# A change to a kernel

A Trainium2 kernel in raw Bass. Each change is traced through the code before it is run; then its result is given, and at the end why.

## The inputs

The reference program's inputs, by name, type and shape:

~~~text
L0_attn_hidden_states: float32 [4, 256, 512]
L0_attn_w_q_down: float32 [512, 192]
L0_attn_w_q_up_nope: float32 [192, 4096]
L0_attn_w_q_up_rope: float32 [192, 2048]
L0_attn_w_kv_down: float32 [512, 64]
L0_attn_w_k_rope: float32 [512, 64]
L0_attn_w_uk: float32 [4096, 64]
L0_attn_w_uv: float32 [4096, 64]
L0_attn_w_out: float32 [4096, 512]
L0_ffn_qweight_gu: uint32 [64, 2752]
L0_ffn_qzeros_gu: uint32 [4, 344]
L0_ffn_scales_gu: float32 [4, 2752]
L0_ffn_g_idx_gu: int32 [512]
L0_ffn_qweight_down: uint32 [172, 512]
L0_ffn_qzeros_down: uint32 [10, 64]
L0_ffn_scales_down: float32 [10, 512]
L0_ffn_g_idx_down: int32 [1376]
L1_attn_w_q: float32 [512, 4096]
L1_attn_w_k: float32 [512, 1024]
L1_attn_w_v: float32 [512, 1024]
L1_attn_w_o: float32 [4096, 512]
L1_attn_w_lq: float32 [512, 128]
L1_attn_w_lk: float32 [128, 4096]
L1_attn_w_lv: float32 [512, 4096]
L1_attn_w_lo: float32 [4096, 512]
L1_ffn_w1: float32 [1376, 512]
L1_ffn_w2: float32 [1376, 512]
L1_ffn_w3: float32 [512, 1376]
~~~

## The kernel

This version passes the check below. Parts that the changes do not touch are left out, as marked.

~~~python
from contextlib import ExitStack
import numpy as np
import concourse.bass as bass
from concourse import mybir
F32 = mybir.dt.float32
R32 = mybir.dt.float32r
U32 = mybir.dt.uint32
I32 = mybir.dt.int32
ALU = mybir.AluOpType
ACT = mybir.ActivationFunctionType
AX_XY = mybir.AxisListType.XY
P = 128
BATCH, SEQ, D = 4, 256, 512
TOK = BATCH * SEQ
TT = TOK // P
KT = D // P
HALF = 512
GROUPS, PER = 8, 4
# ... lines 19 to 22 left out
FT = 11
EPS = 1e-5
# ... lines 25 to 34 left out
def wait(eng, sem, value):
    if isinstance(value, int) and value <= 0:
        return
    eng.wait_ge(sem, value)
def hold(eng, passed, *waits):
    for sem, value in waits:
        wait(eng, sem, value)
    if any(not isinstance(value, int) for _, value in waits):
        eng.sem_inc(passed, 1)
# ... lines 44 to 48 left out
class Pair:
    def __init__(self, ctx, nc, name, shape):
        self.hi = ctx.enter_context(nc.sbuf_tensor(name + "_hi", shape, R32))
# ... lines 52 to 144 stand in the diff
        raw = ctx.enter_context(nc.sbuf_tensor("lq_raw", [P, KT, P], F32))
        W = Pair(ctx, nc, "lq_w", [P, KT, P])
        landed, w_hi, w_ready = sem("landed"), sem("w_hi"), sem("w_ready")
        multiplied, hi_done, lo_done = sem("multiplied"), sem("hi_done"), sem("lo_done")
        block = ctx.enter_context(nc.Block())
        @block.sync
        def _(sp):
            sp.dma_start(raw[:, :, :], w_lq.rearrange("(k p) m -> p k m", p=P)).then_inc(landed, 16)
        @block.vector
        def _(dve):
            dve.wait_ge(landed, 16)
            dve.tensor_copy(W.hi[:, :, :], raw[:, :, :]).then_inc(w_hi, 1)
            dve.wait_ge(w_hi, 1)
            dve.tensor_tensor(W.lo[:, :, :], raw[:, :, :], W.hi[:, :, :].bitcast(F32), ALU.subtract)\
               .then_inc(w_ready, 1)
            for h in range(2):
                dve.wait_ge(hi_done, h + 1)
                at = slice(h * HALF, (h + 1) * HALF)
                dve.tensor_tensor(LQ.lo[:, at], banks[h][:, :], LQ.hi[:, at].bitcast(F32), ALU.subtract)\
                   .then_inc(lo_done, 1)
        @block.scalar
        def _(act):
            for h in range(2):
                act.wait_ge(multiplied, h + 1)
                act.activation(LQ.hi[:, h * HALF:(h + 1) * HALF], banks[h][:, :], ACT.Copy)\
                   .then_inc(hi_done, 1)
        @block.tensor
        def _(pe):
            pe.wait_ge(w_ready, 1)
            for h in range(2):
                for k in range(KT):
                    last = product(pe, banks[h][:, :], W[:, k, :], XT[:, k, h * HALF:(h + 1) * HALF],
                                   k == 0, k == KT - 1)
                last.then_inc(multiplied, 1)
def latent_block(nc, XT, CQ, KC, CV, banks, w_down, cos_d, sin_d):
    N = QL + LAT + ROPE
    with ExitStack() as ctx:
        sb = lambda n, s, d: ctx.enter_context(nc.sbuf_tensor("l_" + n, s, d))
        sem = lambda n: ctx.enter_context(nc.semaphore("l_" + n))
# ... lines 184 to 186 left out
        W = Pair(ctx, nc, "l_w", [P, KT, N])
        landed, w_hi, w_ready = sem("landed"), sem("w_hi"), sem("w_ready")
        multiplied, hi_done, lo_done = sem("multiplied"), sem("hi_done"), sem("lo_done")
# ... lines 190 to 192 left out
        block = ctx.enter_context(nc.Block())
        @block.sync
        def _(sp):
            for d, s in ((raw[:, :, :], w_down.rearrange("(k p) m -> p k m", p=P)), (cos[:, :], cos_d),
                         (sin[:, :], sin_d)):
                sp.dma_start(d, s).then_inc(landed, 16)
        @block.vector
        def _(dve):
# ... lines 201 to 218 left out
            for u, (_, h, rows) in enumerate(units):
                dve.wait_ge(hi_done, u + 1)
                at = slice(h * HALF, (h + 1) * HALF)
                hi, lo = (dst[u // 2]((c, k), at) for c, k in ((CQ.hi, KC.hi), (CQ.lo, KC.lo)))
                src = banks[u][0:rows, :] if u < 4 else straight[:, h, :]
                dve.tensor_tensor(lo, src, hi.bitcast(F32), ALU.subtract)
            dve.wait_ge(hi_done, 7)
# ... lines 226 to 231 left out
        def _(act):
            for u, (_, h, rows) in enumerate(units):
                at = slice(h * HALF, (h + 1) * HALF)
                hi = dst[u // 2]((CQ.hi, KC.hi), at)
                if u < 4:
                    act.wait_ge(multiplied, u + 1)
                else:
                    act.wait_ge(rotated, h + 1)
                act.activation(hi, banks[u][0:rows, :] if u < 4 else straight[:, h, :], ACT.Copy)\
                   .then_inc(hi_done, 1)
            act.wait_ge(multiplied, 7)
            act.activation(CV.hi[:, :, LAT:2 * LAT], banks[6][:, :].rearrange("p (t r) -> p t r", t=TT), ACT.Copy)\
               .then_inc(hi_done, 1)
        @block.tensor
        def _(pe):
            pe.wait_ge(w_ready, 1)
            for u, (at, h, rows) in enumerate(units):
                for k in range(KT):
                    last = product(pe, banks[u][0:rows, :], W[:, k, at:at + rows],
                                   XT[:, k, h * HALF:(h + 1) * HALF], k == 0, k == KT - 1)
                last.then_inc(multiplied, 1)
            for t in range(TT):
                for k in range(KT):
                    last = product(pe, banks[6][:, t * LAT:(t + 1) * LAT], XT[:, k, t * P:(t + 1) * P],
                                   W[:, k, QL:QL + LAT], k == 0, k == KT - 1)
            last.then_inc(multiplied, 1)
L0_GROUPS, PAIRS = 4, 4
# ... lines 259 to 269 left out
def l0_step_units(n, last):
# ... lines 271 to 273 left out
    if n < PAIRS:
# ... lines 275 to 277 left out
    return out
def l0_units(first, last):
    out = [("W", i, 0) for i in range(PAIRS)] + [("A", 0), ("A", 1)] if first else []
# ... lines 281 to 287 stand in the diff
        sem = lambda n: ctx.enter_context(nc.semaphore("a0_" + n))
        pair = lambda n, s: Pair(ctx, nc, "a0_" + n, s)
        raw = sb("raw", [P, 2, 768], F32)
        WN = pair("wn", [P, 2, NP, QL + LAT])
        QW = pair("qw", [P, PAIRS, NP, 2, P])
        WOUT = pair("wout", [P, 2, NP, D])
        WUV = pair("wuv", [P, 2, 3, LAT])
        BH = pair("bh", [P, PAIRS, D])
# ... lines 296 to 299 left out
        mask = sb("mask", [P, P], F32)
        mask_r, ident_r = sb("mask_r", [P, P], R32), sb("ident_r", [P, P], R32)
        straight, crossed = sb("straight", [P, 2, HALF], F32), sb("crossed", [P, 2, HALF], F32)
        probs = sb("probs", [P, 2, NP * 3 * P], F32)
# ... lines 304 to 307 left out
        tables, tables_round, blank = sem("tables"), sem("tables_round"), sem("blank")
# ... lines 309 to 315 left out
        shared, scaled, turned = sem("shared"), sem("scaled"), sem("turned")
        pt_hi, pt_lo, applied, ot_hi, ot_lo = (sem("pt_hi"), sem("pt_lo"), sem("applied"), sem("ot_hi"),
                                               sem("ot_lo"))
        outputted, out_free = sem("outputted"), sem("out_free")
# ... lines 320 to 330 left out
            odd = 0 if first else n0
            names = lists(first, last)
            return {x: base + i for i, x in enumerate(names)}, {x: odd + i for i, x in enumerate(names)}
# ... lines 334 to 340 stand in the diff
            i = name[1]
            if name[0] == "W":
# ... lines 343 to 345 left out
        block = ctx.enter_context(nc.Block())
        @block.sync
        def _(sp):
            sp.dma_start(cos[:, :], cos_d).then_inc(tables, 16)
            sp.dma_start(sin[:, :], sin_d).then_inc(tables, 16)
            sp.dma_start(mask[:, :], mask_d).then_inc(tables, 16)
            def body(g, first, last):
                at, place = span("pieces", first, last, g)
                for _, name in l0_pieces(first, last):
                    kind, i, h, ahead = name
                    slot = place[name] % 2
                    wait(sp, split, at[name] - 1)
                    if kind == "NR":
                        src = w_nr[bass.ds(PAIRS * (g + ahead) + i, 1)]
                    else:
                        src = w_ou[bass.ds(NP * PAIRS * (g + ahead) + NP * i + h, 1)]
                    n = src.shape[-1]
                    sp.dma_start(raw[:, slot, 0:n], src.rearrange("a p n -> (a p) n")).then_inc(landed[slot], 16)
            groups(sp, body)
        @block.gpsimd
        def _(pool):
            def body(g, first, last):
# ... lines 368 to 370 left out
                def split_piece(name):
# ... lines 372 to 385 left out
                    for c, (cell, col, n) in enumerate(cells):
# ... lines 387 to 390 left out
                        pool.tensor_scalar(hi, src, 1.0, 1.0, ALU.mult, ALU.mult).then_inc(split_hi, 1)
                    for c, (cell, col, n) in enumerate(cells):
                        hi, lo = cell((WN.hi, QW.hi, WOUT.hi, WUV.hi)), cell((WN.lo, QW.lo, WOUT.lo, WUV.lo))
# ... lines 394 to 431 left out
        def _(act):
            def body(g, first, last):
                roped, roped_place = span("roped", first, last, g)
                number, place = span("units", first, last, g)
                def rope_high(name):
                    src = straight[:, roped_place[name] % 2, :].rearrange("p (a s) -> p a s", a=NP)
                    act.wait_ge(rope_sum, roped[name] + 1)
                    act.activation(Q.hi[:, name[1] % 2, :, :], src, ACT.Copy).then_inc(rope_hi, 1)
# ... lines 440 to 458 left out
                def probs_high(n, a):
                    act.wait_ge(turned, NP * (L0_STEPS * g + n) + a + 1)
                    if a == 0:
                        wait(act, applied, L0_STEPS * g + n)
                    act.activation(PT.hi[:, 3 * a * P:3 * (a + 1) * P], TURN[:, 0:3 * P], ACT.Copy).then_inc(pt_hi, 1)
                def out_high(n):
                    act.wait_ge(applied, L0_STEPS * g + n + 1)
                    wait(act, outputted, L0_STEPS * g + n - 1)
                    act.activation(OT.hi[:, n % 2, :], AV[:, 0:SEQ], ACT.Copy).then_inc(ot_hi, 1)
                if first:
                    for name in l0_units(True, False)[0:PAIRS + 2]:
# ... lines 470 to 480 left out
                        unit_high(name)
                if last:
# ... lines 483 to 489 stand in the diff
        def _(pe):
            pe.wait_ge(tables_round, 2)
            def body(g, first, last):
# ... lines 493 to 546 left out
                def turn(n, a):
# ... lines 548 to 552 left out
                    last_.then_inc(turned, 1)
# ... lines 554 to 606 left out
        def _(dve):
            dve.memset(crossed[0:LAT, :, :], 0.0)
            dve.memset(WUV.hi[:, :, 1, :].bitcast(F32), 0.0)
            dve.memset(WUV.lo[:, :, 1, :].bitcast(F32), 0.0).then_inc(blank, 1)
            dve.wait_ge(tables, 48)
            dve.tensor_copy(mask_r[:, :], mask[:, :]).then_inc(tables_round, 1)
            dve.tensor_copy(ident_r[:, :], ident[:, :]).then_inc(tables_round, 1)
            def body(g, first, last):
# ... lines 615 to 617 left out
                def rotate(name):
# ... lines 619 to 626 left out
                    dve.tensor_tensor(two(crossed[mid:P, slot, :]), two(bank[LAT:mid, :]), wide(sin[LAT:mid, :]),
                                      ALU.mult).then_inc(rope_crossed, 1)
# ... lines 629 to 644 left out
                def shares(n):
                    dve.wait_ge(exped, NC * (L0_STEPS * g + n + 1))
                    dve.reciprocal(share[:, n % 2, :], total[:, n % 2, :]).then_inc(shared, 1)
                def probs_low(n, a):
                    at = slice(3 * a * P, 3 * (a + 1) * P)
                    dve.wait_ge(pt_hi, NP * (L0_STEPS * g + n) + a + 1)
                    dve.tensor_tensor(PT.lo[:, at], TURN[:, 0:3 * P], PT.hi[:, at].bitcast(F32), ALU.subtract)\
                       .then_inc(pt_lo, 1)
# ... lines 653 to 656 left out
                def add_output(n):
                    b = n % L0_STEPS // PAIRS
                    dve.wait_ge(outputted, L0_STEPS * g + n + 1)
                    for t in range(2):
                        dve.tensor_tensor(X[:, 2 * b + t, :], OUT[t][:, :], X[:, 2 * b + t, :], ALU.add)\
                           .then_inc(out_free, 1)
                if first:
                    for name in l0_units(True, False)[0:PAIRS + 2]:
                        rotate(name) if name[0] == "A" else plain_low(name)
                for n in range(L0_STEPS):
                    units = l0_step_units(n, last)
                    peaks(n)
                    for name in units:
# ... lines 670 to 696 stand in the diff
             (3, ("WO", 2, 1)), (4, ("WO", 3, 0)), (4, ("WO", 3, 1))]
L1_AHEAD = [(11, ("QL", 0)), (12, ("VK", 0)), (12, ("VK", 1)), (13, ("VK", 2)), (13, ("VK", 3)), (14, ("QL", 1)),
# ... lines 699 to 726 left out
def code_on_act():
    out = []
    for i, step in enumerate(CODE_STEP):
        mates = [x for x, other in enumerate(CODE_STEP) if other == step]
# ... lines 731 to 737 stand in the diff
        sb = lambda n, s, d: ctx.enter_context(nc.sbuf_tensor("a1_" + n, s, d))
        sem = lambda n: ctx.enter_context(nc.semaphore("a1_" + n))
# ... lines 740 to 743 left out
        WO = pair("wo", [P, PER, 2, D])
        QK = pair("qk", [P, 6, SEQ])
        VL = pair("vl", [P, 2, 2, VLW])
# ... lines 747 to 757 stand in the diff
        nf_acc, nf_term = sb("nf_acc", [P, 2, LARGEST], F32), sb("nf_term", [P, CODE_RING, LARGEST], F32)
        nf_top, nf_safe, nf_inv = sb("nf_top", [P, 2, 9], F32), sb("nf_safe", [P, 9], F32), sb("nf_inv", [P, 9], F32)
# ... lines 760 to 763 left out
        tables, tables_round = sem("tables"), sem("tables_round")
# ... lines 765 to 771 left out
        shared, scaled, turned = sem("shared"), sem("scaled"), sem("turned")
        pt_hi, pt_lo, applied, ot_hi, ot_lo = (sem("pt_hi"), sem("pt_lo"), sem("applied"), sem("ot_hi"),
                                               sem("ot_lo"))
        outputted, out_free = sem("outputted"), sem("out_free")
# ... lines 776 to 789 left out
            names = lists(first, last)
            return {x: base + i for i, x in enumerate(names)}, {x: odd + i for i, x in enumerate(names)}
# ... lines 792 to 798 stand in the diff
            return b % 2 == 0
        def query_slot(n):
            return 4 + n % 2
        def key_slots(n):
            b, late = n // PER, n % 2
            if keys_first(b):
                return slice(0, 3, 2) if late else slice(0, 2)
            return slice(2, 4) if late else slice(1, 4, 2)
# ... lines 807 to 810 left out
        def rope_width(name):
            return HALF if name[0] == "A" else SEQ
# ... lines 813 to 824 left out
        block = ctx.enter_context(nc.Block())
        @block.sync
# ... lines 827 to 833 stand in the diff
                def load(name):
                    kind, i, ahead = name[0], name[1], name[-1]
                    slot = place[name] % 2
                    wait(sp, split, at[name] - 1)
                    if kind == "WO":
                        src = w_o[bass.ds(PER * g + i, 1), :, name[2] * D:(name[2] + 1) * D]
                    else:
                        src = (w_ql if kind == "QL" else w_vk)[bass.ds(PER * (g + ahead) + i, 1)]
                    n = src.shape[-1]
                    sp.dma_start(raw[:, slot, 0:n], src.rearrange("a p n -> (a p) n")).then_inc(landed[slot], 16)
                def code_load(q):
                    col, n = code_cols(q % PER)
                    hold(sp, passed["sp"], (nf_unit_done, PER * g + q))
                    sp.dma_start(nf_raw[:, 0:n], w_nf[bass.ds(g + q // PER, 1), :, col:col + n]
# ... lines 848 to 863 left out
                if first:
                    col, n = code_cols(0)
                    sp.dma_start(nf_raw[:, 0:n], w_nf[0, :, col:col + n]).then_inc(nf_landed, 16)
# ... lines 867 to 873 left out
            for stored in nf_stored:
                sp.wait_ge(stored, 16 * HEADS // 2)
        @block.gpsimd
        def _(pool):
            def body(g, first, last):
# ... lines 879 to 881 left out
                def split_piece(name):
# ... lines 883 to 886 left out
                    W = {"QL": WQL, "VK": WVK, "WO": WO}[kind]
                    hi, lo = cell(W.hi), cell(W.lo)
# ... lines 889 to 896 left out
                    pool.tensor_scalar(hi, src, 1.0, 1.0, ALU.mult, ALU.mult).then_inc(split_hi, 1)
# ... lines 898 to 939 left out
        def _(act):
            def body(g, first, last):
                roped, roped_place = span("roped", first, last, g)
                number, place = span("units", first, last, g)
                def rope_high(name):
# ... lines 945 to 948 left out
                    act.activation(rope_cell(name, QK.hi), src, ACT.Copy).then_inc(rope_hi, 1)
# ... lines 950 to 967 left out
                def probs_high(n, a):
                    act.wait_ge(turned, NP * (STEPS * g + n) + a + 1)
                    if a == 0:
                        wait(act, applied, STEPS * g + n)
                    act.activation(PT.hi[:, 3 * a * P:3 * (a + 1) * P], TURN[:, 0:3 * P], ACT.Copy).then_inc(pt_hi, 1)
# ... lines 973 to 992 left out
                if first:
                    act.wait_ge(tables, 64)
# ... lines 995 to 1007 left out
                        unit_high(name)
                if last:
# ... lines 1010 to 1016 stand in the diff
        def _(pe):
            pe.wait_ge(tables_round, 2)
            def body(g, first, last):
# ... lines 1020 to 1022 left out
                def piece_ready(kind, i, ahead=0, part=()):
                    name = (kind, i, *part, ahead)
# ... lines 1025 to 1072 left out
                def turn(n, a):
# ... lines 1074 to 1078 left out
                    last_.then_inc(turned, 1)
# ... lines 1080 to 1095 left out
                def output(n):
                    b, j = divmod(n % STEPS, PER)
                    pe.wait_ge(ot_lo, STEPS * g + n + 1)
                    if j == 0:
                        wait(pe, out_free, 2 * (BATCH * g + n // PER))
# ... lines 1101 to 1133 left out
                    output(STEPS - 1)
            groups(pe, body)
# ... lines 1136 to 1142 stand in the diff
                roped, roped_place = span("roped", first, last, g)
                plain, _ = span("plain", first, last, g)
                def rotate(name):
# ... lines 1146 to 1152 left out
                    dve.tensor_tensor(two(row), two(bank[:, 0:n]), cos[:, 0:s, :], ALU.mult)
                    wait(dve, rope_sum, r)
                    dve.tensor_tensor(two(crossed[0:64, 0:n]), two(bank[64:P, 0:n]), sin[64:P, 0:s, :], ALU.mult)
# ... lines 1156 to 1158 left out
                    dve.tensor_tensor(row, row, crossed[:, 0:n], ALU.add).then_inc(rope_sum, 1)
                def plain_low(name):
                    dve.wait_ge(v_hi, plain[name] + 1)
                    dve.tensor_tensor(plain_cell(name, VL.lo), ring[place[name] % 2][:, 0:VLW // 2],
                                      plain_cell(name, VL.hi).bitcast(F32), ALU.subtract).then_inc(ring_free, 1)
# ... lines 1164 to 1172 left out
                def shares(n):
                    dve.wait_ge(exped, NC * (STEPS * g + n + 1))
                    dve.reciprocal(share[:, n % 2, :], total[:, n % 2, :]).then_inc(shared, 1)
                def probs_low(n, a):
                    at = slice(3 * a * P, 3 * (a + 1) * P)
                    dve.wait_ge(pt_hi, NP * (STEPS * g + n) + a + 1)
                    dve.tensor_tensor(PT.lo[:, at], TURN[:, 0:3 * P], PT.hi[:, at].bitcast(F32), ALU.subtract)\
                       .then_inc(pt_lo, 1)
                def out_low(n):
                    dve.wait_ge(ot_hi, STEPS * g + n + 1)
                    dve.tensor_tensor(OT.lo[:, n % 2, :, :], AV[:, :].rearrange("p (a s) -> p a s", a=NP),
                                      OT.hi[:, n % 2, :, :].bitcast(F32), ALU.subtract).then_inc(ot_lo, 1)
                def add_output(n):
                    b = n % STEPS // PER
                    dve.wait_ge(outputted, STEPS * g + n + 1)
                    for t in range(2):
                        dve.tensor_tensor(X[:, 2 * b + t, :], OUT[t][:, :], X[:, 2 * b + t, :], ALU.add)\
                           .then_inc(out_free, 1)
# ... lines 1191 to 1197 left out
                def code_start(q):
# ... lines 1199 to 1208 left out
                    dve.scalar_tensor_tensor(out=nf_safe[:, 0:m], in0=top, scalar=0.0, in1=top, op0=ALU.is_equal,
                                             op1=ALU.add).then_inc(nf_measured, 1)
                    dve.wait_ge(nf_measured, 3 * piece + 2)
                    dve.reciprocal(nf_inv[:, 0:m], nf_safe[:, 0:m]).then_inc(nf_measured, 1)
                    dve.wait_ge(nf_measured, 3 * piece + 3)
                    dve.tensor_tensor(cut(nf_unit), cut(nf_raw), nf_inv[:, 0:m].unsqueeze(2).to_broadcast([P, m, BLK]),
                                      ALU.mult).then_inc(nf_unit_done, 1)
                    dve.wait_ge(nf_unit_done, piece + 1)
                def codes(n):
# ... lines 1218 to 1221 left out
                    for i, step in enumerate(CODE_STEP):
# ... lines 1223 to 1229 left out
                        dve.tensor_scalar(nf_term[:, i % CODE_RING, 0:w], nf_unit[:, 0:w], -BOUNDS[k], JUMPS[k],
                                          ALU.is_ge, ALU.mult).then_inc(nf_terms, 1)
                if first:
                    for name in l1_units(True, False)[0:5]:
                        unit_low(name)
                for n in range(STEPS):
# ... lines 1236 to 1245 stand in the diff
                    if not (first and n < 1):
# ... lines 1247 to 1269 stand in the diff
        W = Pair(ctx, nc, tag + "w", [P, 2, 3, 512])
        H = Pair(ctx, nc, tag + "h", [P, 2, HALF])
        act_gate = sb("act_gate", [P, 2, HALF], F32)
        hidden = sb("hidden", [P, 2, HALF], F32)
# ... lines 1274 to 1276 left out
        h_hi, h_lo, downed, added = sem("h_hi"), sem("h_lo"), sem("downed"), sem("added")
        HT = TT // 2
        UNITS = 2 * FT
        block = ctx.enter_context(nc.Block())
        def cells(u, i):
            m, s = u % FT, u % 2
            if i < 2:
                src = WGU[:, :, i * FT * P + m * P:i * FT * P + (m + 1) * P]
                hi, lo = (x[:, s, i, :].rearrange("p (k f) -> p k f", k=KT) for x in (W.hi, W.lo))
            else:
                src, hi, lo = WD[:, m, :], W.hi[:, s, i, :], W.lo[:, s, i, :]
            return src, hi, lo
        @block.gpsimd
        def _(pool):
            def split_low(u, i):
                if u >= UNITS:
                    return
                src, hi, lo = cells(u, i)
                pool.wait_ge(part_hi[i], u + 1)
                pool.tensor_tensor(lo, src, hi.bitcast(F32), ALU.subtract).then_inc(part_lo[i], 1)
            for u, i in ((0, 0), (0, 1), (1, 0), (1, 1), (0, 2)):
                split_low(u, i)
            for u in range(UNITS):
                split_low(u + 2, 0)
                split_low(u + 2, 1)
                split_low(u + 1, 2)
        @block.scalar
        def _(act):
            def split_high(u, i):
                if u >= UNITS:
                    return
                src, hi, _ = cells(u, i)
                wait(act, (gated, upped, downed)[i], u - 1)
                act.activation(hi, src, ACT.Copy).then_inc(part_hi[i], 1)
            for u, i in ((0, 0), (0, 1), (1, 0), (1, 1), (0, 2)):
                split_high(u, i)
            for u in range(UNITS):
                act.wait_ge(gated, u + 1)
                wait(act, product_done, u - 1)
                act.activation(act_gate[:, u % 2, :], banks[2 * (u % 2)][:, :], ACT.Silu).then_inc(silued, 1)
                split_high(u + 2, 0)
                act.wait_ge(product_done, u + 1)
                wait(act, downed, u - 1)
# ... lines 1320 to 1332 stand in the diff
                dve.wait_ge(downed, FT * (h + 1))
                for t in range(HT):
                    at = h * HT + t
                    dve.tensor_tensor(X[:, at, :], banks[4 + t][:, :], X[:, at, :], ALU.add).then_inc(added, 1)
            for u in range(UNITS):
# ... lines 1338 to 1340 left out
                dve.tensor_tensor(hidden[:, u % 2, :], banks[2 * (u % 2) + 1][:, :], act_gate[:, u % 2, :], ALU.mult)\
                   .then_inc(product_done, 1)
                dve.wait_ge(h_hi, u + 1)
                dve.tensor_tensor(H.lo[:, u % 2, :], hidden[:, u % 2, :], H.hi[:, u % 2, :].bitcast(F32),
# ... lines 1345 to 1356 stand in the diff
            def down(u):
                m, h = u % FT, u // FT
                pe.wait_ge(part_lo[2], u + 1)
                pe.wait_ge(h_lo, u + 1)
                if m == 0:
                    wait(pe, added, HT * h)
                for t in range(HT):
                    last = product(pe, banks[4 + t][:, :], H[:, u % 2, t * P:(t + 1) * P], W[:, u % 2, 2, :],
                                   m == 0, m == FT - 1)
                last.then_inc(downed, 1)
            for u in range(UNITS):
                at = slice(u // FT * HALF, (u // FT + 1) * HALF)
# ... lines 1369 to 1378 left out
def gptq_block(nc, ident, banks, WGU, WD, q):
    G1, G2 = q["s_gu"].shape[0], q["s_d"].shape[0]
    C = FT * P
    with ExitStack() as ctx:
        sb = lambda n, s, d: ctx.enter_context(nc.sbuf_tensor("q_" + n, s, d))
        sem = lambda n: ctx.enter_context(nc.semaphore("q_" + n))
# ... lines 1385 to 1394 left out
        parked = WD[0:G1, :, :].rearrange("g t d -> g (t d)")
# ... lines 1396 to 1405 left out
        block = ctx.enter_context(nc.Block())
        @block.sync
        def _(sp):
            for dst, src in ((packed[:, :], q["q_gu"]), (odd_shift[:, :], q["odd_shift"]),
                             (packed_d[:, :, :], q["q_d"]), (gi1[:, :], q["g_gu"].partition_broadcast(G1)),
                             (gi2, q["g_d"].partition_broadcast(G2)), (number[:, :], q["number"]),
                             (qz1[:, :, :], q["z_gu"]), (qz2[:, :], q["z_d"]), (s1, q["s_gu"]),
                             (s2[:, :], q["s_d"]), (tail_shift[:, :], q["shift_d"])):
                sp.dma_start(dst, src).then_inc(landed, 16)
# ... lines 1415 to 1466 left out
        def _(pe):
            pe.wait_ge(ready, 1)
            for i, (k, c) in enumerate(pieces):
                wait(pe, dequantised, i - 1)
                if k is None:
                    hot, at, n, Z, S = hot2[:, c * P:(c + 1) * P], slice(0, D), D, Z2, S2
                else:
                    first, n = chunks[c]
                    hot, at, Z, S = hot1[:, k * P:(k + 1) * P], slice(first, first + n), Z1, S1
                pe.matmul(banks[2 * (i % 2)][:, 0:n], hot, Z[:, at], start=True, stop=True)
                pe.matmul(banks[2 * (i % 2) + 1][:, 0:n], hot, S.hi[:, at], start=True, stop=False)
                pe.matmul(banks[2 * (i % 2) + 1][:, 0:n], hot, S.lo[:, at], start=False, stop=True)\
                  .then_inc(spread, 1)
def nf4_block(nc, ident, banks, WGU, WD, coded_w):
    with ExitStack() as ctx:
        sb = lambda n, s, d: ctx.enter_context(nc.sbuf_tensor("n_" + n, s, d))
        sem = lambda n: ctx.enter_context(nc.semaphore("n_" + n))
        codes = sb("codes", [P, GROUPS * CODE_COLS], F32)
        landed = [sem(f"landed{g}") for g in range(GROUPS)]
        turned, stored, zeroed = sem("turned"), sem("stored"), sem("zeroed")
        T3 = -(-INTER // P)
        F12 = 2 * T3
        block = ctx.enter_context(nc.Block())
# ... lines 1490 to 1494 left out
        def _(sp):
            for g in range(GROUPS):
                sp.dma_start(codes[:, g * CODE_COLS:(g + 1) * CODE_COLS], coded_w[g]).then_inc(landed[g], 16)
        @block.vector
        def _(dve):
            dve.memset(WGU[:, :, :].rearrange("p k (i f) -> p k i f", i=2)[:, :, :, INTER:FT * P], 0.0)
            dve.memset(WD[:, T3 - 1:FT, :], 0.0).then_inc(zeroed, 1)
        @block.tensor
        def _(pe):
            seen = [0]
            for n in range(F12):
                arrived(pe, (n + 1) * D, seen)
                wait(pe, stored, n - 1)
                tile = codes[:, n * D:(n + 1) * D]
                for k in range(KT):
                    last = pe.transpose(banks[n % 2][:, k * P:(k + 1) * P], tile[:, k:D:KT], ident[:, :])
                last.then_inc(turned, 1)
            arrived(pe, GROUPS * CODE_COLS, seen)
            for m in range(T3):
                n = F12 + m
                rows = min(P, INTER - m * P)
                wait(pe, stored, n - 1)
                for a in range(2):
                    for odd in range(2):
                        at = F12 * D + (2 * a + odd) * INTER + m * P
                        c = (2 * a + odd) * P
                        last = pe.transpose(banks[n % 2][0:rows, c:c + P], codes[:, at:at + rows], ident[:, :])
                last.then_inc(turned, 1)
        @block.scalar
        def _(act):
            for n in range(F12):
                m, i = divmod(n, 2)
                rows = min(P, INTER - m * P)
                act.wait_ge(turned, n + 1)
                at = i * FT * P + m * P
                act.activation(WGU[:, :, at:at + rows],
                               banks[n % 2][:, :].rearrange("p (k f) -> p k f", k=KT)[:, :, 0:rows], ACT.Copy)\
                   .then_inc(stored, 1)
            for m in range(T3):
                n = F12 + m
                rows = min(P, INTER - m * P)
                act.wait_ge(turned, n + 1)
                if m == T3 - 1:
                    act.wait_ge(zeroed, 1)
                act.activation(WD[0:rows, m, :].rearrange("f (a p o) -> f a o p", a=2, o=2),
                               banks[n % 2][0:rows, :].rearrange("f (a o p) -> f a o p", a=2, o=2), ACT.Copy)                   .then_inc(stored, 1)
def kernel_program(nc, x, out, w):
    with ExitStack() as ctx:
        X = ctx.enter_context(nc.sbuf_tensor("X", [P, TT, D], F32))
        ident = ctx.enter_context(nc.sbuf_tensor("ident", [P, P], F32))
        banks = [ctx.enter_context(nc.psum_tensor(f"bank{i}", [P, 512], F32)) for i in range(8)]
# ... lines 1546 to 1585 stand in the diff
    a = {}
    c = np.ascontiguousarray
# ... lines 1588 to 1590 left out
    a["x"] = inputs["L0_attn_hidden_states"].reshape(TOK, D)
    tiles = lambda m, n: c(m[order].reshape(KT, P, n, -1).transpose(2, 1, 0, 3)).reshape(n, P, -1)
    a["w_lq"] = inputs["L1_attn_w_lq"][order]
    lk = inputs["L1_attn_w_lk"].reshape(P, HEADS, HD).transpose(1, 0, 2)
    a["l1_ql"] = c(np.concatenate([tiles(inputs["L1_attn_w_q"], HEADS), lk], axis=2))
    both_kv = np.concatenate([inputs["L1_attn_w_" + n][order].reshape(KT, P, GROUPS, -1) for n in ("k", "v", "lv")], axis=3)
    a["l1_vk"] = c(both_kv.transpose(2, 0, 1, 3)).reshape(GROUPS * KT, P, -1)
    a["l1_o"] = c(np.concatenate([inputs["L1_attn_w_o"].reshape(HEADS, P, D),
# ... lines 1599 to 1674 left out
~~~

## The check

Each version is built for the chip and then run in the instruction-level simulator with its race detector on. The run must end, and the outputs must be finite and agree with the reference within bounds. A version can fail by a data race, a semaphore race, a deadlock, NaN or inf, wrong values, a read of memory that it has not written, or a refusal by the build. The simulator fills memory that was never written with NaN and refuses most reads of bytes that still belong to an earlier tile. The race detector takes semaphore waits and drains, with what follows from them, as order. Queue order serves between TensorE's matmuls and transposes, except in the row-tile case below; on another engine it does not order a compute instruction's write after an earlier compute instruction's read, whatever the distance. It also counts as data races, when nothing orders them, two engines on one PSUM bank and 32-partition quadrant, reads included; two matmuls from different row tiles of one tiling mode into one bank and quadrant; and two Pool instructions in which different Q7 cores both read or both write the same 16 partitions, the cores being counted from each operand's start partition. A wait on an engine's compute instruction covers its earlier compute instructions. Most reads of SBUF or PSUM bytes last written under another tensor's name are refused, padding included.

## Change 1, to the kernel above

~~~diff
--- before.py
+++ after.py
@@ -52,93 +52,62 @@
         self.lo = ctx.enter_context(nc.sbuf_tensor(name + "_lo", shape, R32))
     def __getitem__(self, key):
         return self.hi[key], self.lo[key]
-def norm_buffers(ctx, nc):
-    sizes = (("stats", [P, TT, 6]), ("moments", [P, TT, 2]), ("root", [P, TT]), ("inverse", [P, TT]))
-    signals = ("stats_done", "moments_done", "var_ready", "root_ready", "inverse_done", "x_ready")
-    return {**{n: ctx.enter_context(nc.sbuf_tensor("ln_" + n, s, F32)) for n, s in sizes},
-            **{n: ctx.enter_context(nc.semaphore("ln_" + n)) for n in signals}}
-def measure(dve, X, norm, normed, tiles):
-    for t in tiles:
-        dve.bn_stats(norm["stats"][:, t, :], X[:, t, :]).then_inc(norm["stats_done"], 1)
-    for t in tiles:
-        dve.wait_ge(norm["stats_done"], TT * normed + t + 1)
-        dve.bn_aggr(norm["moments"][:, t, :], norm["stats"][:, t, :]).then_inc(norm["moments_done"], 1)
-def variance(dve, norm, normed, tiles):
-    at = slice(tiles[0], tiles[-1] + 1)
-    dve.wait_ge(norm["moments_done"], TT * normed + tiles[-1] + 1)
-    dve.tensor_scalar(norm["root"][:, at], norm["moments"][:, at, 1], EPS, None, ALU.add)\
-       .then_inc(norm["var_ready"], 1)
-def deviation(act, norm, normed, part, tiles):
-    at = slice(tiles[0], tiles[-1] + 1)
-    act.wait_ge(norm["var_ready"], 2 * normed + part + 1)
-    act.activation(norm["moments"][:, at, 1], norm["root"][:, at], ACT.Sqrt).then_inc(norm["root_ready"], 1)
-def normalise(dve, X, norm, normed, part, tiles):
-    at = slice(tiles[0], tiles[-1] + 1)
-    dve.wait_ge(norm["root_ready"], 2 * normed + part + 1)
-    dve.reciprocal(norm["inverse"][:, at], norm["moments"][:, at, 1]).then_inc(norm["inverse_done"], 1)
-    dve.wait_ge(norm["inverse_done"], 2 * normed + part + 1)
-    for t in tiles:
-        dve.tensor_scalar(X[:, t, :], X[:, t, :], norm["moments"][:, t, 0:1], norm["inverse"][:, t:t + 1],
-                          ALU.subtract, ALU.mult).then_inc(norm["x_ready"], 1)
-def transposed_block(nc, X, XT, ident, banks, signals, norm, normed, flipped, early):
+def transposed_block(nc, tag, X, XT, ident, banks, signals, normed, flipped):
     with ExitStack() as ctx:
-        turned, hi_done, lo_done = signals
-        late = range(early, TT)
+        sb = lambda n, s, d: ctx.enter_context(nc.sbuf_tensor(tag + n, s, d))
+        stats = sb("stats", [P, TT, 6], F32)
+        moments = sb("moments", [P, TT, 2], F32)
+        root = sb("root", [P, TT], F32)
+        inverse = sb("inverse", [P, TT], F32)
+        stats_done, moments_done, var_ready, root_ready, inverse_done, x_ready, turned, hi_done, lo_done = signals
+        normalise = normed is not None
         block = ctx.enter_context(nc.Block())
         def bank_view(t):
-            return banks[t % 4][:, :].rearrange("p (k c) -> p k c", k=KT)
+            return banks[t % 2][:, :].rearrange("p (k c) -> p k c", k=KT)
         @block.vector
         def _(dve):
-            def low(t):
-                dve.wait_ge(hi_done, TT * flipped + t + 1)
-                dve.tensor_tensor(XT.lo[:, :, t * P:(t + 1) * P], bank_view(t),
-                                  XT.hi[:, :, t * P:(t + 1) * P].bitcast(F32),
-                                  ALU.subtract).then_inc(lo_done, 1)
-            if normed is not None:
-                measure(dve, X, norm, normed, late)
-                variance(dve, norm, normed, late)
-                low(0)
-                normalise(dve, X, norm, normed, 1, late)
-            for t in range(0 if normed is None else 1, TT):
-                low(t)
+            if normalise:
+                for t in range(TT):
+                    dve.bn_stats(stats[:, t, :], X[:, t, :]).then_inc(stats_done, 1)
+                for t in range(TT):
+                    dve.wait_ge(stats_done, TT * normed + t + 1)
+                    dve.bn_aggr(moments[:, t, :], stats[:, t, :]).then_inc(moments_done, 1)
+                dve.wait_ge(moments_done, TT * (normed + 1))
+                dve.tensor_scalar(root[:, :], moments[:, :, 1], EPS, None, ALU.add).then_inc(var_ready, 1)
+                dve.wait_ge(root_ready, normed + 1)
+                dve.reciprocal(inverse[:, :], moments[:, :, 1]).then_inc(inverse_done, 1)
+                dve.wait_ge(inverse_done, normed + 1)
+                for t in range(TT):
+                    dve.tensor_scalar(X[:, t, :], X[:, t, :], moments[:, t, 0:1], inverse[:, t:t + 1],
+                                      ALU.subtract, ALU.mult).then_inc(x_ready, 1)
+            if XT is not None:
+                for t in range(TT):
+                    dve.wait_ge(hi_done, TT * flipped + t + 1)
+                    dve.tensor_tensor(XT.lo[:, :, t * P:(t + 1) * P], bank_view(t),
+                                      XT.hi[:, :, t * P:(t + 1) * P].bitcast(F32),
+                                      ALU.subtract).then_inc(lo_done, 1)
         @block.scalar
         def _(act):
-            def high(t):
-                act.wait_ge(turned, TT * flipped + t + 1)
-                act.activation(XT.hi[:, :, t * P:(t + 1) * P], bank_view(t), ACT.Copy)\
-                   .then_inc(hi_done, 1)
-            high(0)
-            if normed is not None:
-                deviation(act, norm, normed, 1, late)
-            for t in range(1, TT):
-                high(t)
+            if normalise:
+                act.wait_ge(var_ready, normed + 1)
+                act.activation(moments[:, :, 1], root[:, :], ACT.Sqrt).then_inc(root_ready, 1)
+            if XT is not None:
+                for t in range(TT):
+                    act.wait_ge(turned, TT * flipped + t + 1)
+                    act.activation(XT.hi[:, :, t * P:(t + 1) * P], bank_view(t), ACT.Copy)\
+                       .then_inc(hi_done, 1)
         @block.tensor
         def _(pe):
+            if XT is None:
+                return
             for t in range(TT):
-                if normed is not None:
-                    pe.wait_ge(norm["x_ready"], TT * normed + t + 1)
-                if t >= 4:
-                    pe.wait_ge(lo_done, TT * flipped + t - 3)
+                if normalise:
+                    pe.wait_ge(x_ready, TT * normed + t + 1)
+                if t >= 2:
+                    pe.wait_ge(lo_done, TT * flipped + t - 1)
                 for k in range(KT):
-                    last = pe.transpose(banks[t % 4][:, k * P:(k + 1) * P], X[:, t, k:D:KT], ident[:, :])
+                    last = pe.transpose(banks[t % 2][:, k * P:(k + 1) * P], X[:, t, k:D:KT], ident[:, :])
                 last.then_inc(turned, 1)
-def last_block(nc, X, out, norm, normed, stored):
-    late = range(TT // 2, TT)
-    with nc.Block() as block:
-        @block.vector
-        def _(dve):
-            measure(dve, X, norm, normed, late)
-            variance(dve, norm, normed, late)
-            normalise(dve, X, norm, normed, 1, late)
-        @block.scalar
-        def _(act):
-            deviation(act, norm, normed, 1, late)
-        @block.sync
-        def _(sp):
-            for t in late:
-                sp.wait_ge(norm["x_ready"], TT * normed + t + 1)
-                sp.dma_start(out[t * P:(t + 1) * P, :], X[:, t, :]).then_inc(stored, 16)
-            sp.wait_ge(stored, 16 * (1 + len(late)))
 def latent_query_block(nc, XT, LQ, banks, w_lq):
     with ExitStack() as ctx:
         sem = lambda n: ctx.enter_context(nc.semaphore("lq_" + n))
@@ -281,7 +250,7 @@
     for n in range(L0_STEPS):
         out += l0_step_units(n, last)
     return out
-def l0_attention_block(nc, X, CQ, KC, CV, norm, normed, ident, banks, w_nr, w_ou, cos_d, sin_d, mask_d):
+def l0_attention_block(nc, X, CQ, KC, CV, ident, banks, w_nr, w_ou, cos_d, sin_d, mask_d):
     NP = 2
     with ExitStack() as ctx:
         sb = lambda n, s, d: ctx.enter_context(nc.sbuf_tensor("a0_" + n, s, d))
@@ -334,7 +303,7 @@
         assert len(l0_pieces(False, False)) % 2 == 0 and len(l0_units(False, False)) % 2 == 0
         def groups(eng, body):
             body(0, True, False)
-            for g in range(1, L0_GROUPS - 1):
+            with eng.Fori(1, L0_GROUPS - 1) as g:
                 body(g, False, False)
             body(L0_GROUPS - 1, False, True)
         def plain_cells(name, bank, x):
@@ -483,7 +452,6 @@
                     out_high(L0_STEPS - 2)
                     for a in range(NP):
                         probs_high(L0_STEPS - 1, a)
-                    deviation(act, norm, normed, 0, range(TT - 2))
                     out_high(L0_STEPS - 1)
             groups(act, body)
         @block.tensor
@@ -670,27 +638,22 @@
                         if name[0] == "A":
                             rotate(name)
                     shares(n)
+                    if not (first and n < 1):
+                        probs_low(n - 1, 0)
                     if not (first and n < 2):
                         out_low(n - 2)
                     if not (first and n < 1):
-                        probs_low(n - 1, 0)
                         probs_low(n - 1, 1)
                     if n % PAIRS == 2 and not (first and n < 3):
                         add_output(n - 3)
-                        if last and n > PAIRS:
-                            tiles = range(2 * (n // PAIRS) - 2, 2 * (n // PAIRS))
-                            dve.wait_ge(out_free, 2 * (BATCH * g + n // PAIRS))
-                            measure(dve, X, norm, normed, tiles)
                     for name in units:
                         if name[0] != "A":
                             plain_low(name)
                 if last:
-                    variance(dve, norm, normed, range(TT - 2))
                     out_low(L0_STEPS - 2)
                     for a in range(NP):
                         probs_low(L0_STEPS - 1, a)
                     out_low(L0_STEPS - 1)
-                    normalise(dve, X, norm, normed, 0, range(TT - 2))
                     add_output(L0_STEPS - 1)
             groups(dve, body)
 L1_PIECES = [(1, ("WO", 0, 0)), (1, ("WO", 0, 1)), (2, ("WO", 1, 0)), (2, ("WO", 1, 1)), (3, ("WO", 2, 0)),
@@ -731,7 +694,7 @@
         out.append(mates.index(i) >= (len(mates) + 1) // 2)
     return out
 CODE_ACT = code_on_act()
-def l1_attention_block(nc, X, XT, LQ, norm, normed, ident, banks, w_ql, w_vk, w_o, cos_d, sin_d, mask_d, w_nf, nf_edges, coded_w):
+def l1_attention_block(nc, X, XT, LQ, ident, banks, w_ql, w_vk, w_o, cos_d, sin_d, mask_d, w_nf, nf_edges, coded_w):
     NP = 2
     VLW = (PER + 1) * HD
     with ExitStack() as ctx:
@@ -747,11 +710,11 @@
         PT = pair("pt", [P, NP * 3 * P])
         OT = pair("ot", [P, 2, NP, SEQ])
         cos, sin = sb("cos", [P, 2, SEQ], F32), sb("sin", [P, 2, SEQ], F32)
+        mask = sb("mask", [P, P], F32)
         mask_r, ident_r = sb("mask_r", [P, P], R32), sb("ident_r", [P, P], R32)
         straight = sb("straight", [P, 2, HALF], F32)
         crossed = sb("crossed", [P, HALF], F32)
         probs = sb("probs", [P, 2, NP * 3 * P], F32)
-        mask = probs[:, 0, 0:P]
         dip, total, share = sb("dip", [P, 2, 4], F32), sb("total", [P, 2, 4], F32), sb("share", [P, 2, 4], F32)
         LARGEST = CODE_AT[4] - CODE_AT[3]
         nf_raw, nf_unit = sb("nf_raw", [P, LARGEST], F32), sb("nf_unit", [P, LARGEST], F32)
@@ -792,7 +755,7 @@
         assert len(l1_pieces(False, False)) % 2 == 0 and len(l1_units(False, False)) % 2 == 0
         def groups(eng, body):
             body(0, True, False)
-            for g in range(1, GROUPS - 1):
+            with eng.Fori(1, GROUPS - 1) as g:
                 body(g, False, False)
             body(GROUPS - 1, False, True)
         def keys_first(b):
@@ -827,7 +790,7 @@
         def _(sp):
             sp.dma_start(cos[:, :, :], cos_d).then_inc(tables, 16)
             sp.dma_start(sin[:, :, :], sin_d).then_inc(tables, 16)
-            sp.dma_start(mask, mask_d).then_inc(tables, 16)
+            sp.dma_start(mask[:, :], mask_d).then_inc(tables, 16)
             sp.dma_start(edges[:, :], nf_edges).then_inc(tables, 16)
             def body(g, first, last):
                 at, place = span("pieces", first, last, g)
@@ -1010,7 +973,6 @@
                     out_high(STEPS - 2)
                     for a in range(NP):
                         probs_high(STEPS - 1, a)
-                    deviation(act, norm, normed, 0, range(TT - 2))
                     out_high(STEPS - 1)
             groups(act, body)
         @block.tensor
@@ -1136,7 +1098,7 @@
         @block.vector
         def _(dve):
             dve.wait_ge(tables, 64)
-            dve.tensor_copy(mask_r[:, :], mask).then_inc(tables_round, 1)
+            dve.tensor_copy(mask_r[:, :], mask[:, :]).then_inc(tables_round, 1)
             dve.tensor_copy(ident_r[:, :], ident[:, :]).then_inc(tables_round, 1)
             def body(g, first, last):
                 number, place = span("units", first, last, g)
@@ -1236,10 +1198,10 @@
                     peaks(n)
                     codes(n)
                     shares(n)
+                    if not (first and n < 1):
+                        probs_low(n - 1, 0)
                     if not (first and n < 2):
                         out_low(n - 2)
-                    if not (first and n < 1):
-                        probs_low(n - 1, 0)
                     units = l1_step_units(n, last)
                     for name in units[0:1]:
                         unit_low(name)
@@ -1247,23 +1209,17 @@
                         probs_low(n - 1, 1)
                     if n % PER == 2 and not (first and n < 3):
                         add_output(n - 3)
-                        if last and n > PER:
-                            tiles = range(2 * (n // PER) - 2, 2 * (n // PER))
-                            dve.wait_ge(out_free, 2 * (BATCH * g + n // PER))
-                            measure(dve, X, norm, normed, tiles)
                     for name in units[1:]:
                         unit_low(name)
                 if last:
-                    variance(dve, norm, normed, range(TT - 2))
                     out_low(STEPS - 2)
                     for a in range(NP):
                         probs_low(STEPS - 1, a)
                     out_low(STEPS - 1)
                     code_end(PER - 1)
-                    normalise(dve, X, norm, normed, 0, range(TT - 2))
                     add_output(STEPS - 1)
             groups(dve, body)
-def ffn_block(nc, tag, X, XT, banks, WGU, WD, norm, normed, out, stored):
+def ffn_block(nc, tag, X, XT, banks, WGU, WD):
     with ExitStack() as ctx:
         sb = lambda n, s, d: ctx.enter_context(nc.sbuf_tensor(tag + n, s, d))
         sem = lambda n: ctx.enter_context(nc.semaphore(tag + n))
@@ -1320,13 +1276,6 @@
                 act.activation(H.hi[:, u % 2, :], hidden[:, u % 2, :], ACT.Copy).then_inc(h_hi, 1)
                 split_high(u + 2, 1)
                 split_high(u + 1, 2)
-                if u == FT + 1:
-                    deviation(act, norm, normed, 0, range(HT))
-        if out is not None:
-            @block.sync
-            def _(sp):
-                sp.wait_ge(norm["x_ready"], TT * normed + HT)
-                sp.dma_start(out[0:HALF, :].rearrange("(t p) d -> p t d", p=P), X[:, 0:HT, :]).then_inc(stored, 16)
         @block.vector
         def _(dve):
             def add(h):
@@ -1345,12 +1294,6 @@
                                   ALU.subtract).then_inc(h_lo, 1)
                 if u == FT:
                     add(0)
-                    dve.wait_ge(added, HT)
-                    measure(dve, X, norm, normed, range(HT))
-                if u == FT + 1:
-                    variance(dve, norm, normed, range(HT))
-                if u == FT + 3:
-                    normalise(dve, X, norm, normed, 0, range(HT))
             add(1)
         @block.tensor
         def _(pe):
@@ -1546,40 +1489,46 @@
         started, stored = ctx.enter_context(nc.semaphore("started")), ctx.enter_context(nc.semaphore("stored"))
         XT = Pair(ctx, nc, "XT", [P, KT, TOK])
         coded_w = nc.dram_tensor("coded_w", (GROUPS, P, CODE_COLS), F32, kind="Internal").ap()
-        signals = [ctx.enter_context(nc.semaphore("t_" + n)) for n in ("turned", "hi_done", "lo_done")]
-        norm = norm_buffers(ctx, nc)
+        signals = [ctx.enter_context(nc.semaphore("t_" + n)) for n in
+                   ("stats_done", "moments_done", "var_ready", "root_ready", "inverse_done", "x_ready", "turned",
+                    "hi_done", "lo_done")]
         with nc.Block() as block:
             @block.sync
             def _(sp):
                 sp.dma_start(X[:, :, :], x.rearrange("(t p) d -> p t d", p=P)).then_inc(started, 16)
                 sp.dma_start(ident[:, :], w["ident"]).then_inc(started, 16)
                 sp.wait_ge(started, 32)
-        transposed_block(nc, X, XT, ident, banks, signals, norm, None, 0, TT)
+        transposed_block(nc, "t0_", X, XT, ident, banks, signals, None, 0)
         with ExitStack() as scope:
             CQ, KC = Pair(scope, nc, "CQ", [P, 2, TOK]), Pair(scope, nc, "KC", [P, TOK])
             CV = Pair(scope, nc, "CV", [P, TT, 3 * LAT])
             latent_block(nc, XT, CQ, KC, CV, banks, w["w_down"], w["l0_cos"], w["l0_sin"])
-            l0_attention_block(nc, X, CQ, KC, CV, norm, 0, ident, banks, w["l0_nr"], w["l0_ou"], w["l0_qcos"], w["l0_qsin"],
+            l0_attention_block(nc, X, CQ, KC, CV, ident, banks, w["l0_nr"], w["l0_ou"], w["l0_qcos"], w["l0_qsin"],
                                w["mask"])
         with ExitStack() as scope:
             WGU = scope.enter_context(nc.sbuf_tensor("WGU0", [P, KT, 2 * FT * P], F32))
             WD = scope.enter_context(nc.sbuf_tensor("WD0", [P, FT, D], F32))
             gptq_block(nc, ident, banks, WGU, WD, w)
-            transposed_block(nc, X, XT, ident, banks, signals, norm, 0, 1, TT - 2)
-            ffn_block(nc, "f0_", X, XT, banks, WGU, WD, norm, 1, None, None)
-        transposed_block(nc, X, XT, ident, banks, signals, norm, 1, 2, TT // 2)
+            transposed_block(nc, "t1_", X, XT, ident, banks, signals, 0, 1)
+            ffn_block(nc, "f0_", X, XT, banks, WGU, WD)
+        transposed_block(nc, "t2_", X, XT, ident, banks, signals, 1, 2)
         with ExitStack() as scope:
             LQ = Pair(scope, nc, "LQ", [P, TOK])
             latent_query_block(nc, XT, LQ, banks, w["w_lq"])
-            l1_attention_block(nc, X, XT, LQ, norm, 2, ident, banks, w["l1_ql"], w["l1_vk"], w["l1_o"], w["l1_cos"],
+            l1_attention_block(nc, X, XT, LQ, ident, banks, w["l1_ql"], w["l1_vk"], w["l1_o"], w["l1_cos"],
                                w["l1_sin"], w["mask"], w["w_nf"], w["nf_edges"], coded_w)
         with ExitStack() as scope:
             WGU = scope.enter_context(nc.sbuf_tensor("WGU1", [P, KT, 2 * FT * P], F32))
             WD = scope.enter_context(nc.sbuf_tensor("WD1", [P, FT, D], F32))
             nf4_block(nc, ident, banks, WGU, WD, coded_w)
-            transposed_block(nc, X, XT, ident, banks, signals, norm, 2, 3, TT - 2)
-            ffn_block(nc, "f1_", X, XT, banks, WGU, WD, norm, 3, out, stored)
-        last_block(nc, X, out, norm, 3, stored)
+            transposed_block(nc, "t3_", X, XT, ident, banks, signals, 2, 3)
+            ffn_block(nc, "f1_", X, XT, banks, WGU, WD)
+        transposed_block(nc, "t4_", X, None, ident, banks, signals, 3, None)
+        with nc.Block() as block:
+            @block.sync
+            def _(sp):
+                sp.dma_start(out.rearrange("(t p) d -> p t d", p=P), X[:, :, :]).then_inc(stored, 16)
+                sp.wait_ge(stored, 16)
 def width_order():
     return np.arange(D).reshape(P, KT).T.reshape(-1)
 def laid_out(inputs):
~~~

### Trace

1. Hunks in order.
 - The `norm_buffers`/`measure`/`variance`/`deviation`/`normalise`/`last_block` helpers go. `transposed_block` allocates its own `stats`, `moments`, `root`, `inverse`, norms all 8 tiles at once, and flips through `banks[t % 2]`.
 - L0: signature; `eng.Fori(1, L0_GROUPS - 1)` replaces `range`; ACT `deviation` goes; DVE `probs_low(n - 1, 0)` moves ahead of `out_low(n - 2)`; the norm calls and the `out_free` wait go.
 - L1: the same, plus `mask` becomes its own [P, P] F32 tensor.
 - FFN: loses the early norm, and its early store.
 - Program: nine shared semaphores, calls renamed, a `t4_` block with `XT` None, one final store.

2. Norm semaphores over the calls. `normed` is None, 0, 1, 2, 3 for t0 to t4. Each normalising call adds 8 to `stats_done`, `moments_done` and `x_ready`, and 1 to `var_ready`, `root_ready` and `inverse_done`. For t2 (`normed` 1): the first `stats_done` wait is 8+0+1 = 9, the last 16; `moments_done` waits 16; `var_ready`, `root_ready` and `inverse_done` wait 2; `x_ready` waits 9 to 16. For t4: 25 to 32, 32, 4, 25 to 32. All match the increments. No other block increments these now that FFN and attention norm calls are gone.

3. Does the in-place `moments[:, :, 1]` race? `bn_aggr` writes it; DVE waits `moments_done` at 8(normed+1), then the EPS add reads it and increments `var_ready`. ACT waits `var_ready` before writing the square root into it, so the write follows the read. DVE waits `root_ready` before `reciprocal`, then `inverse_done` before the `tensor_scalar` reads `inverse` and the mean. X is overwritten after `bn_stats` read it: the `stats_done` waits cover all eight reads. Ordered throughout.

4. Is X final when `bn_stats` reads it? `add_output(STEPS - 1)` and FFN `add(1)` sit in the earlier Block. The replaced code measured tiles 6 and 7 at the head of the next Block, straight after `add_output` wrote them in the previous one, and had no wait there. The new read of tiles 0 to 5 crosses the same Block end, later than before. The removed `out_free` and `added` waits guarded only same-block reads that no longer exist.

5. The two-bank flip. `flipped` is 0..3, so `turned`, `hi_done` and `lo_done` start at 8·flipped. PE t=0,1 use banks 0,1 freely. t=2 waits `lo_done` ≥ 8f+1, which is `low(0)`, the last reader of bank 0. t=7 waits 8f+6, which is `low(5)` on bank 1. ACT `high(t)` waits `turned` 8f+t+1; DVE `low(t)` waits `hi_done` 8f+t+1, so DVE never shares a bank with ACT on tile t. `high(t+1)` runs beside `low(t)` in the other bank. `high(t+2)` needs the turn of t+2, which needs `low(t)`. No bank conflict.

6. Could it deadlock? DVE finishes all norm work before any `low`, needing only ACT's square root, which ACT issues first. PE waits `x_ready`, and DVE provides all eight before it waits on `hi_done`. In t4 PE returns, ACT does the root only, and `TT * flipped` is never evaluated with None. No cycle.

7. New names. `t1_stats` and its fellows are written by `bn_stats`, `bn_aggr`, the EPS add, ACT and `reciprocal` before they are read, under the same name in the same block. In t0 they are allocated and never read. L1 `mask` is written by DMA, and `tables` ≥ 64 covers four DMAs of 16 before the `tensor_copy`. Space: `mask` adds 512 B per partition; the lasting norm buffers removed were 192+64+32+32 = 320 B, so L1 grows by 192 B. The L1 total cannot be formed since sizes are left out.

8. `Fori`. Does a register g break anything printed? `wait` lets a non-int through to `wait_ge`, and for g ≥ 1 the printed values, such as `L0_STEPS * g + n - 1`, are not negative. `hold` has a branch for non-int values that increments `passed`, so the machinery for register waits is in place. Slots: `n % 2`, `place[name] % 2` and `2 * b + t` must be Python ints; `span` keeps a separate `odd` place, and the asserts demand even piece and unit counts per middle group, so parity repeats. DRAM offsets go through `bass.ds`. The bodies with `last` still run with int g. Some `hold` calls are left out, so the counts they wait for are not shown.

9. The moved `probs_low(n - 1, 0)`. Does any reader depend on the old order? It waits `pt_hi` for (n-1, 0), which comes from ACT after `turned`, and after `applied` of step n-2. `out_low(n - 2)` waits `ot_hi`, which ACT posts after `applied` n-2. Data: `PT.lo` and TURN against `OT.lo` and AV, disjoint. A wait on both parts of `pt_lo` for n-1 still covers `out_low(n - 2)`, because `probs_low(n - 1, 1)` stays after it.

10. Could step 9 form a cycle? One would arise only if PE's `output(n - 2)`, which waits `ot_lo`, stood before `turn(n - 1, 0)`, or if ACT's path to `probs_high(n - 1, 0)` needed `ot_lo`. ACT's printed waits are `turned` and `applied` for probs and `applied` and `outputted` for out; `out_high(n - 2)` asks only for `outputted` of n-4, which needs the earlier `out_low(n - 4)`. That closes the ACT side. The PE step order is left out, so this remains open and is not guessed at. The tail keeps `out_low(S-2)` first, matching ACT's printed tail.

11. FFN and the end. ACT and DVE lose only norm calls; `add(0)` still follows the `downed` wait in `add`. The final store reads X in a Block after t4, raises `stored` by 16 from zero, and waits 16. All 8 tiles go out through one access pattern like the load's.

12. Weighing. Every printed count, bank and order holds. The open risks are the unseen PE order for step 9, the unseen `hold` calls under `Fori`, and 192 B of L1 growth. The riskiest new access is PE rewriting `banks[t % 2]` after two tiles, closed by `pe.wait_ge(lo_done, TT * flipped + t - 1)`. A pass is forecast.

Verdict before the run: it passes the check (chance of passing: 84 in 100).

### Result

The version passed the check. It also gave the right result on a Trainium2 chip.

## Why change 1 passed

A near version deadlocked:

~~~text
DeadlockException: Deadlock detected!
simulate(): machine quiescent with 48 timeline(s) still parked — deadlock:
  core 0 I-1257: parked on SemWait { wait: SyncWait { sync_type: semaphore, id: 142, ant_name: Some("a0_applied"), wait_mode: sem_ge_imm, wait_value: Some(1), wait_reg: None }, receive_overhead_ns: 8 }
  core 0 I-2615: parked on SemWait { wait: SyncWait { sync_type: semaphore, id: 141, ant_name: Some("a0_pt_lo"), wait_mode: sem_ge_imm, wait_value: Some(2), wait_reg: None }, receive_overhead_ns: 29 }
[cut]
~~~

From that version to this one:

~~~diff
--- before.py
+++ after.py
@@ -643,4 +643,5 @@
                     if not (first and n < 2):
                         out_low(n - 2)
+                    if not (first and n < 1):
                         probs_low(n - 1, 1)
                     if n % PAIRS == 2 and not (first and n < 3):
~~~

One place easily broken is the L0 vector loop, where the two halves of `probs_low` now stand on either side of `out_low(n - 2)`. At `first` and n=1 both halves of step 0 must run while `out_low` is still skipped. In this version the second half has its own `if not (first and n < 1):`, so `pt_lo` reaches 2 in that trip.

The near version lacks that line, and `probs_low(n - 1, 1)` falls under `if not (first and n < 2):`. At n=1 only `probs_low(0, 0)` runs, so `pt_lo` stops at 1. I-2615 is parked on `a0_pt_lo` at 2, likely the PE before it applies step 0. I-1257 is parked on `a0_applied` at 1, likely ACT: `probs_high(1, 0)` or `out_high(0)`, since both ask for 1.

The next increment of `pt_lo` would be `probs_low(1, 0)` at n=2, which needs `pt_hi` at 3, and that comes from `probs_high(1, 0)`, itself waiting on `applied` at 1. So `pt_lo` does not reach 2 later either.

The rule comes from the code: a wait on a count is met only if that many increments are issued without needing the wait itself. The PE lines are left out, but the message shows the wait value.

The trace in hindsight. The forecast was right, but no step decided it on the real risk: steps 9 and 10 tested the order of `probs_low` and `out_low`, never the guards at `first`, n=1. Step 12 named the two-bank flip as riskiest instead.

Step 4 is false in "at the head of the next Block, straight after `add_output`": tiles 6 and 7 were the late ones after attention only, and there the Block of `gptq_block` or `nf4_block` stands between. For t2 and the final block the late tiles were 4 to 7, following `add(1)` in the Block just before, and the early ones 0 to 3. Step 2 is false in its last "25 to 32" for t4: the PE returns there, so no `x_ready` wait is issued. Step 11 is false in "ACT and DVE lose only norm calls": `dve.wait_ge(added, HT)` goes too.

Other recounted numbers hold. Step 10 rested on the unseen PE order and step 8 on unseen `hold` calls; the pass settles both for the simulator.

To carry over. When calls under one guard are split or moved around another guarded call, list which calls run on the first few trips under each `if`, and add up the increments against the count the consumer waits for.
